# A change to a kernel

A Trainium2 kernel in raw Bass. Each change is traced through the code before it is run; then its result is given, and at the end why.

## The inputs

From the reference program:

~~~python
kernel_name = 'mk_vit_tower_cls_d4_tok_img768_r4_af86bf'
~~~

The reference program's inputs, by name, type and shape:

~~~text
x: float32 [64, 64, 64, 3]
cls_tok: float32 [1, 1, 192]
L0_tok_W: float32 [768, 192]
L0_tok_b: float32 [192]
L0_tok_pos_emb: float32 [16, 192]
L0_attn_qkv_w: float32 [576, 192]
L0_attn_qkv_b: float32 [576]
L0_attn_proj_w: float32 [192, 192]
L0_attn_proj_b: float32 [192]
L0_attn_q_norm_w: float32 [16]
L0_attn_k_norm_w: float32 [16]
L0_ffn_norm1_w: float32 [192]
L0_ffn_w_qkv: float32 [192, 1152]
L0_ffn_w_out: float32 [768, 192]
L0_ffn_norm2_w: float32 [192]
L0_ffn_w_router: float32 [192, 16]
L0_ffn_w_gate_up: float32 [16, 192, 768]
L0_ffn_w_down: float32 [16, 384, 192]
L1_attn_A_real: float32 [192, 64]
L1_attn_A_imag: float32 [192, 64]
L1_attn_B_mat: float32 [192, 64]
L1_attn_C_mat: float32 [192, 64]
L1_attn_log_delta: float32 [192]
L1_ffn_w1: float32 [768, 192]
L1_ffn_b1: float32 [768]
L1_ffn_alpha_w1: float32 [768]
L1_ffn_alpha_a1: float32 [192]
L1_ffn_w2: float32 [192, 768]
L1_ffn_b2: float32 [192]
L1_ffn_alpha_w2: float32 [192]
L1_ffn_alpha_a2: float32 [768]
L2_attn_qkv_w: float32 [576, 192]
L2_attn_qkv_b: float32 [576]
L2_attn_qkv_B: float32 [576, 192]
L2_attn_proj_w: float32 [192, 192]
L2_attn_proj_b: float32 [192]
L2_attn_proj_B: float32 [192, 192]
L2_ffn_moe0_W1: float32 [192, 768]
L2_ffn_moe0_b1: float32 [768]
L2_ffn_moe0_W2: float32 [768, 192]
L2_ffn_moe0_b2: float32 [192]
L2_ffn_A1_W: float32 [5, 192, 768]
L2_ffn_A1_b: float32 [5, 768]
L2_ffn_A2_W: float32 [5, 768, 192]
L2_ffn_A2_b: float32 [5, 192]
L2_ffn_G_W: float32 [6, 192, 2]
L2_ffn_mids: int32 [64]
L3_attn_sp_w: float32 [16, 192]
L3_attn_sp_b: float32 [16]
L3_attn_in_w: float32 [576, 192]
L3_attn_in_b: float32 [576]
L3_attn_out_w: float32 [192, 192]
L3_attn_out_b: float32 [192]
L3_attn_qw: float32 []
L3_ffn_Wg: float32 [192, 4]
L3_ffn_bg: float32 [4]
L3_ffn_W1: float32 [4, 192, 768]
L3_ffn_b1: float32 [4, 768]
L3_ffn_W2: float32 [4, 768, 192]
L3_ffn_b2: float32 [4, 192]
~~~

## The kernel

This version passes the check below. Parts that the changes do not touch are left out, as marked.

~~~python
from contextlib import ExitStack
import numpy as np
import concourse.bass as bass
from concourse import mybir
from concourse.alu_op_type import AluOpType as ALU
F32 = mybir.dt.float32
BF16 = mybir.dt.bfloat16
I32 = mybir.dt.int32
U32 = mybir.dt.uint32
ACT = mybir.ActivationFunctionType
AX_X = mybir.AxisListType.X
B = 64
NP = 16
N = NP + 1
T = B * N
D = 192
HD = 96
# ... lines 18 to 20 left out
NC = 4
IC = B // NC
CW = IC * N
# ... lines 24 to 33 left out
QH = 12
EARLY = 6
KVH = 3
WD = 64
# ... lines 38 to 50 left out
    def sb(self, name, shape, dt=F32):
        return self.ctx.enter_context(self.nc.sbuf_tensor(name, shape, dt))
    def keep_sem(self, name):
        return self.ctx.enter_context(self.nc.semaphore(name))
    def sem(self, name):
        self.of_stage.append(self.nc.alloc_semaphore(name))
        return self.of_stage[-1]
# ... lines 58 to 60 left out
    def idle_products(self, n, bank, width=512):
        for _ in range(n):
            self.nc.tensor.matmul(self.ps[bank][:, 0:width], self.ident, self.con[:, 0:width], start=True, stop=True)
# ... lines 64 to 79 left out
def chunk(ap3, c):
    return ap3[:, :, c * CW:(c + 1) * CW]
class Norm:
    def __init__(self, env, name, x, done, counts, var_banks=(1,) * NC, left=0):
        self.env, self.x, self.done, self.counts, self.var_banks = env, x, done, counts, list(var_banks)
        self.mean_bank, self.kept = 0, NC - left
        new_sem = env.handed_sem if left else env.sem
# ... lines 87 to 92 left out
        self.ready = new_sem(name + "_x_ready")
    def mean(self, pe, c):
# ... lines 95 to 100 left out
        if c < self.kept:
            pe.wait_ge(self.done, self.counts[c])
        nc, env = self.env.nc, self.env
# ... lines 104 to 107 left out
        nc, env = self.env.nc, self.env
# ... lines 109 to 111 left out
    def square(self, act, c):
        nc, env = self.env.nc, self.env
# ... lines 114 to 116 left out
        nc.scalar.activation(env.sq[:, c % 2], chunk(self.x, c), ACT.Square).then_inc(self.squared, 1)
    def var(self, pe, c):
        nc, env = self.env.nc, self.env
# ... lines 120 to 127 left out
    def rstd(self, act, c):
        nc, env = self.env.nc, self.env
        act.wait_ge(self.var_ready, c + 1)
        if c >= 2:
            act.wait_ge(self.ready, c - 1)
# ... lines 133 to 135 left out
    def scale(self, dve, c):
        nc, env = self.env.nc, self.env
        dve.wait_ge(self.rstd_ready, c + 1)
        nc.vector.tensor_tensor(chunk(self.x, c), chunk(self.x, c), env.rs[:, c % 2, None, :].broadcast_to([HD, 2, CW]),
                                ALU.mult).then_inc(self.ready, 1)
    def overlapped(self, first, second, engine, start, stop=NC, begun=False):
# ... lines 142 to 147 left out
class Weights:
    def __init__(self, env, region, name, dram):
        self.env, self.region, self.name, self.dram = env, region, name, dram
        self.allocate()
    def sb(self, n, shape, dt=F32):
        return self.region.enter_context(self.env.nc.sbuf_tensor(f"{self.name}_{n}", shape, dt))
    def sem(self, n):
        return self.env.keep_sem(f"{self.name}_{n}")
class NarrowWeights(Weights):
    def allocate(self):
        self.wqkv, self.wo = self.sb("wqkv", [HD, 2, 3 * D]), self.sb("wo", [HD, 2, D])
        self.w_in, self.wo_in = self.sem("w_in"), self.sem("wo_in")
# ... lines 160 to 162 left out
            self.gate_in = self.sem("gate_in")
    def load(self, sp):
        sp.dma_start(self.wqkv[:], self.dram["wqkv"]).then_inc(self.w_in, 16)
        sp.dma_start(self.wo[:], self.dram["wo"]).then_inc(self.wo_in, 16)
        if "wsp" in self.dram:
            sp.dma_start(self.wsp[:], self.dram["wsp"]).then_inc(self.wo_in, 16)
# ... lines 169 to 180 stand in the diff
        self.w1, self.w2 = self.sb("w1", [128, NF, D]), self.sb("w2", [HD, 2, FF])
        self.r1, self.r2 = self.sb("r1", [128, NF, D], BF16), self.sb("r2", [HD, 2, FF], BF16)
        self.inverse = self.sb("inverse", [128, NF + 2])
        self.m1r, self.m2r = self.sb("m1r", [128, D]), self.sb("m2r", [128, FF])
        self.q1, self.q2 = self.sb("q1", [HD, 2, FF], BF16), self.sb("q2", [128, NF, D], BF16)
        self.mean1, self.mean2, self.inv1, self.inv2 = (self.sb(n, [128, 1]) for n in ("mean1", "mean2", "inv1", "inv2"))
        self.s1, self.s2 = self.sb("s1", [128, NF]), self.sb("s2", [HD, 2])
        self.limit, self.low, self.high = (self.sb(n, [128, 1]) for n in ("limit", "low", "high"))
        self.w_in, self.m_in = self.sem("w_in"), self.sem("m_in")
    def load(self, sp):
        d = self.dram
        sp.dma_start(self.w1[:], d["w1"]).then_inc(self.w_in, 16)
        sp.dma_start(self.w2[:], d["w2"]).then_inc(self.w_in, 16)
        sp.dma_start(self.m1r[:], d["aa1"].broadcast_to([128, D])).then_inc(self.m_in, 16)
        sp.dma_start(self.m2r[:], d["aa2"].broadcast_to([128, FF])).then_inc(self.m_in, 16)
class ClassWeights(Weights):
    PARTS = ((0, 1), (2, 3), (4,), (5,))
    def allocate(self):
        self.w1, self.w2 = self.sb("w1", [HD, 6, 2, FF]), self.sb("w2", [128, 6, FF // 128, D])
        self.gw = self.sb("gw", [HD, 2, NCLS, 2])
        self.gw_in, self.w_in = self.sem("gw_in"), [self.sem(f"w{i}_in") for i in range(6)]
    def load_part(self, sp, part):
        if part == 0:
            sp.dma_start(self.gw[:], self.dram["gw"]).then_inc(self.gw_in, 16)
        for i in self.PARTS[part]:
            w1d = self.dram["p1"] if i == 0 else self.dram["e1"][i - 1]
            w2d = self.dram["p2"] if i == 0 else self.dram["e2"][i - 1]
            sp.dma_start(self.w1[:, i], w1d.rearrange("(a p) f -> p a f", p=HD)).then_inc(self.w_in[i], 16)
            sp.dma_start(self.w2[:, i], w2d.rearrange("(j p) f -> p j f", p=128)).then_inc(self.w_in[i], 16)
class RouterWeights(Weights):
# ... lines 211 to 218 left out
    def load(self, sp):
        sp.dma_start(self.wr[:], self.dram["wr"]).then_inc(self.small_in, 16)
        if "bg" in self.dram:
            sp.dma_start(self.bg[:], self.dram["bg"].broadcast_to(self.bg.shape)).then_inc(self.small_in, 16)
            sp.dma_start(self.b2[:], self.dram["b2"].broadcast_to(self.b2.shape)).then_inc(self.small_in, 16)
class ExpertWeights(Weights):
    def allocate(self):
        up, down = self.dram["up"], self.dram["down"]
        self.E, rows = up.shape[0], up.shape[1]
        self.rows, self.loaded = rows, 48 if HD < rows < 128 else 32
        self.wu = self.sb("wu", [rows, self.E, *up.shape[2:]])
        self.wd = self.sb("wd", [128, self.E, down.shape[1] // 128, D])
        self.w_in = [self.sem(f"w{e}_in") for e in range(self.E)]
    def load_part(self, sp, part):
        self.load(sp, range(part, part + 1))
    def load(self, sp, some=None):
        for e in some or range(self.E):
            whole = HD if self.rows < 128 else 128
            sp.dma_start(self.wu[0:whole, e], self.dram["up"][e, 0:whole]).then_inc(self.w_in[e], 16)
            if self.rows > whole:
                sp.dma_start(self.wu[HD:, e], self.dram["up"][e, HD:]).then_inc(self.w_in[e], 16)
            sp.dma_start(self.wd[:, e], self.dram["down"][e].rearrange("(j p) f -> p j f", p=128)).then_inc(self.w_in[e], 16)
# ... lines 241 to 247 left out
class Response:
    def __init__(self, env, region, dram):
        nc = env.nc
        def sb(n, shape):
            return region.enter_context(nc.sbuf_tensor("response_" + n, shape, F32))
        self.env, self.prm_dram, self.steps = env, dram["prm"], 0
# ... lines 254 to 258 left out
        self.prm_in, self.dve_step, self.act_step, self.pool_step, self.ready = (
            env.keep_sem("response_" + n) for n in ("prm_in", "dve_step", "act_step", "pool_step", "ready"))
# ... lines 261 to 344 left out
    def on_pool(self, pool, part):
# ... lines 346 to 350 left out
        for i, at, n in (((0, 2, 1), (0, 3, 1), (1, 4, 2), (1, 6, 2)), ((2, 8, 4), (2, 12, 4), (3, 16, 1)))[part]:
# ... lines 352 to 357 left out
        if part == 1:
            pool.sem_inc(self.ready, 1)
    def sum_up(self, dve):
        dve.wait_ge(self.ready, 1)
        self.env.nc.vector.reduce_sum(self.env.taps[:], self.y[:], AX_X)
def stage_tokens(env, patches, w, pos, response, ahead=()):
    nc = env.nc
    with ExitStack() as ctx:
# ... lines 366 to 369 left out
        w_in, pos_in, zero_ready = env.sem("tok_w_in"), env.sem("tok_pos_in"), env.sem("zero_ready")
# ... lines 371 to 373 left out
        ln = Norm(env, "tok_ln", env.x, placed, [2 * (c + 1) for c in range(NC)], var_banks=(1, 2, 3, 1), left=1)
        block = ctx.enter_context(nc.Block())
        @block.sync
        def _(sp):
            sp.dma_start(ws[:], w).then_inc(w_in, 16)
# ... lines 379 to 387 left out
        def _(act):
# ... lines 389 to 391 left out
            act.dma_start(response.prm[:], response.prm_dram).then_inc(response.prm_in, 16)
# ... lines 393 to 401 left out
        def _(pe):
            pe.wait_ge(w_in, 16)
# ... lines 404 to 421 left out
        def _(dve):
# ... lines 423 to 428 left out
            for c in range(NC):
# ... lines 430 to 439 left out
                if c == 1:
                    response.first_power()
                    response.next_power(0)
                if c >= 2:
                    ln.scale(dve, c - 2)
                if c == 2:
                    response.next_power(1)
                    response.next_power(2)
            ln.scale(dve, NC - 2)
        @block.gpsimd
        def _(pool):
            pool.memset(zero[:], 0.0).then_inc(zero_ready, 1)
            pool.memset(env.ln_eps[:], LN_EPS)
# ... lines 453 to 459 stand in the diff
    with ExitStack() as ctx:
        def sb(n, shape, dt=F32):
            return ctx.enter_context(nc.sbuf_tensor(name + "_" + n, shape, dt))
        def sem(n):
            return env.sem(name + "_" + n)
        wqkv, wo, w_in, wo_in = weights.wqkv, weights.wo, weights.w_in, weights.wo_in
# ... lines 466 to 476 left out
        v_rows = nc.dram_tensor(name + "_v_rows", (NC, 2 * CW + 1, HD), F32).ap()
# ... lines 478 to 516 left out
        pt_ready, pt_evicted, ctx_ready, ct_scaled, ct_turned, ctx_evicted, added = (
            sem(n) for n in ("pt_ready", "pt_evicted", "ctx_ready", "ct_scaled", "ct_turned", "ctx_evicted", "added"))
        ln = Norm(env, name + "_ln", x, added, [2 * (c + 1) for c in range(NC)], var_banks=(0,) * NC, left=left)
# ... lines 520 to 526 left out
        NT = 4
        @block.sync
        def _(sp):
            def write_values(c):
                rows = v_rows[c, 0:2 * CW].rearrange("(a t) d -> t a d", a=2)
                for u in range(2):
                    sp.wait_ge(v_taken, 2 * c + 1)
                    sp.dma_start(rows[128 * u:128 * (u + 1)], vtok[:, c % 2, u * D:(u + 1) * D].rearrange("p (a d) -> p a d", a=2)).then_inc(v_written, 16)
                for a in range(2):
                    sp.wait_ge(v_taken, 2 * c + 2)
                    sp.dma_start(rows[256:CW, a], vtok[SLOT * (a + 1) - (CW - 256):SLOT * (a + 1), c % 2, 2 * D:2 * D + HD]).then_inc(v_written, 16)
# ... lines 538 to 548 left out
            write_values(0)
            sp.wait_ge(v_padded, 16)
            read_values(0)
            for c in range(NC):
                if c + 1 < NC:
                    write_values(c + 1)
# ... lines 555 to 560 stand in the diff
                pe.wait_ge(env.con_in, 16)
            def project(c, j, done, m):
                if c in carried:
                    pe.wait_ge(before.ready, c + 1)
                for a in range(2):
                    last = nc.tensor.matmul(ps[2 + m][0:HD, 0:CW], wqkv[:, a, j * D + m * HD:j * D + (m + 1) * HD],
                                            chunk(x, c)[:, a], start=a == 0, stop=a == 1)
                last.then_inc(done, 1)
            def project_k(c):
                for m in range(2):
                    if c >= 1:
                        pe.wait_ge(qk_evicted, NT * (c - 1) + 2 + m + 1)
                    project(c, 1, k_proj, m)
            def project_q(c, halves=(0, 1)):
                for m in halves:
                    pe.wait_ge(qk_evicted, NT * c + m + 1)
                    project(c, 0, q_proj, m)
            def values(c):
                if c in carried:
                    pe.wait_ge(before.ready, c + 1)
# ... lines 581 to 584 left out
                elif c >= 2 and rms:
                    pe.wait_ge(head_log, NT * c)
# ... lines 587 to 607 left out
            def head_mean_square(t):
                pe.wait_ge(head_sq, t + 1)
                if t >= NT and t % NT == 0:
                    pe.wait_ge(v_taken, 2 * min(t // NT + 1, NC))
# ... lines 612 to 616 left out
            def scores(g):
                c = g // GPC
                pe.wait_ge(qk_ready, NT * c + NT)
# ... lines 620 to 668 left out
            def weigh(g):
# ... lines 670 to 673 left out
                if g == G - 1:
                    pe.wait_ge(qk_evicted, NT * NC)
                elif g >= 1:
                    pe.wait_ge(ct_scaled, g)
                if g >= 1 and g % GPC == 0:
                    pe.wait_ge(added, 2 * (g // GPC - 1) + 1)
# ... lines 680 to 709 left out
            def project_out(c):
                pe.wait_ge(wo_in, 32 if quantum else 16)
                pe.wait_ge(ctx_evicted, 2 * GPC * (c + 1))
                for m in range(2):
                    to = ps[1 - m]
# ... lines 715 to 730 left out
            pe.wait_ge(w_in, 16)
# ... lines 732 to 758 left out
            for c in range(NC - 1):
# ... lines 760 to 790 left out
                if rms or quantum:
# ... lines 792 to 796 left out
                    else:
                        pe.wait_ge(qk_evicted, NT * NC)
# ... lines 799 to 826 left out
            if not left:
# ... lines 828 to 831 left out
                else:
                    pe.wait_ge(router.small_in, 48)
                    pe.wait_ge(ln.ready, L)
# ... lines 835 to 841 left out
        def _(act):
            pre = name
            def take(c, t):
                is_k, m = t < 2, t % 2
                n = NT * c + t
                act.wait_ge(k_proj if is_k else q_proj, 2 * c + m + 1)
                if c >= 2:
                    if is_k:
                        act.wait_ge(k_spread[m], c - 1)
                    else:
                        act.wait_ge(scored, GPC * (c - 1))
                dst = (k if is_k else q)[:, c % 2, m, 0:CW]
                bias = cols(env, pre + ("_kb" if is_k else "_qb"))[0:HD, m:m + 1]
                nc.scalar.activation(dst, ps[2 + m][0:HD, 0:CW], ACT.Identity, bias=bias).then_inc(qk_evicted, 1)
                if rms:
                    act.wait_ge(qk_evicted, n + 1)
                    if n >= 2:
                        act.wait_ge(head_ms, n - 1)
                    nc.scalar.activation(rsq[:, n % 2], dst, ACT.Square).then_inc(head_sq, 1)
# ... lines 861 to 1029 left out
        def _(pool):
# ... lines 1031 to 1042 left out
            for c in range(1, NC if rms else 0):
                pool.wait_ge(qk_ready, NT * c + 1)
# ... lines 1045 to 1050 left out
        def _(dve):
# ... lines 1052 to 1058 left out
            def spread_keys(c, a):
                dve.wait_ge(qk_ready, NT * c + a + 1)
# ... lines 1061 to 1065 left out
            def add(c):
                for m in range(2):
                    dve.wait_ge(o_proj, 2 * c + m + 1)
                    hc = chunk(env.h, c)[:, m]
                    V.scalar_tensor_tensor(hc, ps[1 - m][0:HD, 0:CW], ob[:, m:m + 1], hc,
                                           ALU.add, ALU.add).then_inc(added, 1)
# ... lines 1072 to 1194 left out
class Rms:
    def __init__(self, env, name, src, dst, w, bank, ready_src=None, per_chunk=1, early=False):
        self.bank = env.ps[bank]
        new_sem = env.handed_sem if early else env.sem
        self.env, self.src, self.dst, self.w, self.ready_src, self.per_chunk = env, src, dst, w, ready_src, per_chunk
# ... lines 1200 to 1203 left out
        self.ready = new_sem(name + "_ready")
    def square(self, act, c):
        nc, env = self.env.nc, self.env
# ... lines 1207 to 1210 left out
        nc.scalar.activation(self.sq[:, c % 2], chunk(self.src, c), ACT.Square).then_inc(self.squared, 1)
    def mean(self, pe, c):
        nc, env = self.env.nc, self.env
# ... lines 1214 to 1219 left out
    def factor(self, act, c):
        nc, env = self.env.nc, self.env
        act.wait_ge(self.mean_ready, c + 1)
        if c >= 2:
            act.wait_ge(self.ready, 2 * (c - 1))
# ... lines 1225 to 1227 left out
    def scale(self, dve, c):
        nc = self.env.nc
        dve.wait_ge(self.factor_ready, c + 1)
        for a in range(2):
            nc.vector.scalar_tensor_tensor(chunk(self.dst, c)[:, a], chunk(self.src, c)[:, a], self.w[0:HD, a:a + 1],
                                           self.rs[:, c % 2], ALU.mult, ALU.mult).then_inc(self.ready, 1)
def stage_wide_attention(env, name, weights, n1, before, router, ahead=()):
    nc = env.nc
    x, x2, ps = env.x, env.x2, env.ps
    JQ = QH // 2
    R = JQ * N
    KC = KVH * N
    KS = KVH * SLOT
    TQK = JQ + KVH
    NT = TQK + 1
    RB = 4
    ROUTED = 2 * CW // 128
    with ExitStack() as ctx:
        def sb(n, shape, dt=F32):
# ... lines 1247 to 1253 stand in the diff
        k = sb("k", [128, 2, KVH, CW])
        vtok = sb("vtok", [128, 2, 2 * D + HD])
        vt = sb("vt", [KS, 2, IC, WD])
        v_rows = nc.dram_tensor(name + "_v_rows", (NC, CW + 1, D), F32).ap()
        s = sb("s", [R, 2, GI, KC])
        mx = sb("mx", [R, 2, GI])
        sm = sb("sm", [R, 2, GI])
        p = sb("p", [R, 2, 2, GI, KVH, SLOT])
        pt = sb("pt", [KS, 2, 2, GI, R])
        cx = sb("cx", [128, 2, JQ, CW])
        rsq2, rrs2 = sb("rsq2", [HD, 2, 2, CW]), sb("rrs2", [HD, 2, CW])
        added = sem("added")
        L = NC - 1
        n1.bank, n1.ready_src = ps[0], before.ready
        before.mean_bank = before.var_banks[L] = 1
        n2 = Rms(env, name + "_n2", x, x2, cols(env, "n2w"), 1, added, 2)
        n2.sq, n2.rs = rsq2, rrs2
        zeroed, projected, taken, swapped, sin_done, cos_done, turned = (
            sem(n) for n in ("zeroed", "projected", "taken", "swapped", "sin_done", "cos_done", "turned"))
# ... lines 1273 to 1280 left out
        def _(sp):
            def write_values(c):
                sp.wait_ge(taken, NT * (c + 1))
# ... lines 1284 to 1286 left out
                    sp.dma_start(v_rows[c, 256:CW, m * HD:(m + 1) * HD],
                                 vtok[SLOT * (m + 1) - (CW - 256):SLOT * (m + 1), c % 2, 2 * D:2 * D + HD]).then_inc(v_written, 16)
            def read_values(c):
                sp.wait_ge(v_written, 64 * (c + 1))
                if c >= 2:
                    sp.wait_ge(filled, fill_of(GPC * (c - 1) - 1, 5) + 1)
# ... lines 1293 to 1324 stand in the diff
                            nc.tensor.matmul(to[:, u * D:(u + 1) * D], chunk(x2, c)[:, a, 128 * u:128 * (u + 1)], wv[:, a], start=a == 0, stop=a == 1)
                    for a in range(2):
                        for m in range(2):
                            last = nc.tensor.matmul(to[SLOT * m:SLOT * (m + 1), 2 * D:2 * D + HD], chunk(x2, c)[:, a, CW - SLOT:CW],
                                                    wv[:, a, m * HD:(m + 1) * HD], start=a == 0, stop=a == 1)
                last.then_inc(projected, 1)
            def scores(g):
                c = g // GPC
                pe.wait_ge(turned, TQK * (c + 1))
                if g >= 1:
                    pe.wait_ge(masked, g)
                for i in range(GI):
                    i16 = (g % GPC) * GI + i
                    for e in range(2):
                        last = nc.tensor.matmul(ps[4 + e][0:R, i * KC:(i + 1) * KC], q[e * WD:(e + 1) * WD, c % 2, i16, :],
# ... lines 1340 to 1346 left out
            def weigh(g, u):
# ... lines 1348 to 1350 left out
                if u < 4:
                    to, e = bank(g, u), u % 2
# ... lines 1353 to 1355 left out
                else:
                    j = u - 4
                    pe.wait_ge(moved, fill_of(g, 1 + 2 * j) + 1)
                    if u == 4 and g % GPC == 0:
                        pe.wait_ge(v_in[c % 2], 16 * KVH * (c // 2 + 1))
                    to = bank(g, u)
                    for i in range(4):
                        for e in range(2):
                            last = nc.tensor.matmul(to[e * WD:(e + 1) * WD, i * R:(i + 1) * R], vt[:, c % 2, (g % GPC) * GI + 4 * j + i, :],
                                                    pt[:, g % 2, e, 4 * j + i, :], start=True, stop=True)
                last.then_inc(filled, 1)
            def project_out(c, parts):
                pe.wait_ge(moved, fill_of(GPC * c + GPC - 1, 5) + 1)
                for m in parts:
                    if c + 1 < NC:
                        pe.wait_ge(taken, NT * (c + 2))
                    else:
                        pe.wait_ge(added, 2 * (c - 1) + m + 1)
                    for j in range(JQ):
# ... lines 1375 to 1389 stand in the diff
                if more:
                    project(c + 1, 0)
                else:
                    env.idle_products(1, 0)
                scores(2 * c + 1)
                if c >= 1:
# ... lines 1396 to 1403 stand in the diff
                    pe.wait_ge(router.small_in, 16)
# ... lines 1405 to 1413 stand in the diff
                for u in range(6):
# ... lines 1415 to 1422 stand in the diff
                project_out(c, (1,))
            env.idle_products(1, 6)
            n2.mean(pe, NC - 1)
            env.idle_products(2, 6)
        @block.scalar
        def _(act):
            def take(c, t):
                n = NT * c + t
                act.wait_ge(projected, n + 1)
                if t < TQK:
                    r = TQK * c + t
                    if r >= RB:
                        act.wait_ge(turned, r - RB + 1)
                    nc.scalar.activation(raw[:, r % RB], ps[2 + t % 2][:, 0:CW], ACT.Copy).then_inc(taken, 1)
                else:
                    if c >= 2:
                        act.wait_ge(v_written, 64 * (c - 1))
                    nc.scalar.activation(vtok[:, c % 2, 0:2 * D], ps[2 + t % 2][:, 0:2 * D], ACT.Copy)
                    nc.scalar.activation(vtok[0:2 * SLOT, c % 2, 2 * D:], ps[2 + t % 2][0:2 * SLOT, 2 * D:2 * D + HD], ACT.Copy).then_inc(taken, 1)
            def exponent(g):
                act.wait_ge(shifted, g + 1)
                nc.scalar.activation(s[:], s[:], ACT.Exp, scale=WD ** -0.5).then_inc(expd, 1)
            def move_weighed(g, u):
# ... lines 1446 to 1450 left out
                else:
# ... lines 1452 to 1454 left out
                    nc.scalar.activation(cx[:, c % 2, :, o:o + 4 * N].rearrange("p j (i n) -> p i j n", n=N),
                                         ps[6 + n % 2][:, 0:4 * R].rearrange("p (i j n) -> p i j n", i=4, j=JQ), ACT.Copy).then_inc(moved, 1)
            act.preload_act_table_set("natural_log_exp_and_others")
            for t in range(NT):
                take(0, t)
# ... lines 1460 to 1463 left out
            for c in range(NC):
                more = c + 1 < NC
                exponent(2 * c)
                if c >= 1:
                    n2.square(act, c - 1)
                if more:
                    take(c + 1, 0)
                if c + 2 < NC:
# ... lines 1472 to 1491 stand in the diff
        def _(pool):
            pool.memset(vt[:], 0.0).then_inc(zeroed, 1)
            def table(tab):
                return tab[:, None, :].broadcast_to([128, IC, N])
            def by_token(ap):
                return ap.rearrange("p (i n) -> p i n", n=N)
            def turn(c):
                for t in range(TQK):
                    r = TQK * c + t
                    pool.wait_ge(swapped, r + 1)
                    if c > 0:
                        nc.gpsimd.tensor_tensor(by_token(raw[:, r % RB]), by_token(raw[:, r % RB]), table(env.cos), ALU.mult).then_inc(cos_done, 1)
# ... lines 1504 to 1506 left out
            for c in range(NC):
                if c + 1 < NC:
                    turn(c + 1)
                pool.wait_ge(added, 2 * c + 2)
                nc.gpsimd.tensor_tensor(chunk(env.h, c), chunk(env.h, c), chunk(x, c), ALU.add).then_inc(h_added, 1)
            pool.wait_ge(h_added, NC)
        @block.vector
        def _(dve):
            def swap(c, t):
                r = TQK * c + t
                dve.wait_ge(taken, NT * c + t + 1)
                nc.vector.stream_shuffle(swp[:, r % RB], raw[:, r % RB], [i ^ 1 for i in range(32)]).then_inc(swapped, 1)
                if c == 0:
                    dve.wait_ge(swapped, r + 1)
                    nc.vector.tensor_tensor(raw[:, r % RB].rearrange("p (i n) -> p i n", n=N),
                                            ps[2 + t % 2][:, 0:CW].rearrange("p (i n) -> p i n", n=N),
                                            env.cos[:, None, :].broadcast_to([128, IC, N]), ALU.mult).then_inc(cos_done, 1)
            def turn(c, t):
                r = TQK * c + t
                dve.wait_ge(cos_done, r + 1)
# ... lines 1527 to 1532 left out
                else:
                    nc.vector.tensor_tensor(k[:, c % 2, t - JQ], raw[:, r % RB], swp[:, r % RB], ALU.add).then_inc(turned, 1)
# ... lines 1535 to 1567 left out
            for c in range(NC):
                more = c + 1 < NC
# ... lines 1570 to 1589 left out
                for m in range(2):
# ... lines 1591 to 1594 left out
                    nc.vector.tensor_tensor(xc, ps[2 + m][0:HD, 0:CW], xc, ALU.add).then_inc(added, 1)
            n2.scale(dve, NC - 1)
            dve.wait_ge(n2.ready, 2 * NC)
def stage_routed_ffn(env, name, router, experts, src, E, K, TL, norm_out, load_experts=False, out=None):
    nc = env.nc
    ps = env.ps
    top2 = K == 2
    RT = 128
    NR = -(-T // RT)
# ... lines 1604 to 1606 left out
    BW = 384
# ... lines 1608 to 1610 left out
    REST, KT = D - 128, 128 if top2 else HD
    assert 2 * TL >= (T * K + E * (HT - 1)) // HT and TL >= 6
    END = (TL - 1) % 2
    with ExitStack() as ctx:
        def sb(n, shape, dt=F32):
            return ctx.enter_context(nc.sbuf_tensor(name + "_" + n, shape, dt))
        def sem(n):
            return env.sem(name + "_" + n)
# ... lines 1619 to 1622 left out
        before = sb("before", [RT, NR + 1, E])
# ... lines 1624 to 1630 left out
        back, taken = sb("back", [RT, TL], U32), sb("taken", [RT, TL], U32)
# ... lines 1632 to 1637 left out
        if top2:
            share = sb("share", [RT, 2, NR])
            top8, at8, at = sb("top8", [RT, NR, 8]), sb("at8", [RT, NR, 8], U32), sb("at", [RT, K, NR])
# ... lines 1641 to 1660 left out
        small_in, w_in = router.small_in, experts.w_in
# ... lines 1662 to 1673 left out
        out_turned, added, ones_ready, summed = sem("out_turned"), sem("added"), sem("ones_ready"), sem("summed")
        ln = Norm(env, name + "_ln", env.x, added, [-(-(c + 1) * CW // RT) for c in range(NC)], var_banks=(1, 6, 7, 1), left=2 if norm_out else 0)
        assert ln.counts == [3, 5, 7, 9] and NR == 9
        block = ctx.enter_context(nc.Block())
        def rows(t):
# ... lines 1679 to 1693 left out
        def read_back(eng, k):
            for b in range(-(-NR // 2)):
                t, n = 2 * b, min(2, NR - 2 * b)
                at = AT + k * T + t * RT
                if rows(t) == RT:
                    eng.dma_start(yb[k][:, t:t + n], y_rows[at:at + n * RT, :].rearrange("(t p) d -> p t d", p=RT)).then_inc(y_back[b], 16)
                else:
                    eng.dma_start(yb[k][0:LAST, t], y_rows[at:at + LAST, :]).then_inc(y_back[b], 16)
        @block.sync
        def _(sp):
# ... lines 1704 to 1706 left out
            for e in range(min(E, FIRST)):
                sp.wait_ge(w_in[e], experts.loaded)
# ... lines 1709 to 1712 left out
            for e in range(FIRST, E + 1):
                if e < E:
                    experts.load(sp, range(e, e + 1))
                if e > FIRST:
                    sp.wait_ge(w_in[e - 1], experts.loaded)
# ... lines 1718 to 1723 left out
        def _(pe):
# ... lines 1725 to 1775 left out
            def up(i, p, e):
                pe.wait_ge(x_moved, i + 1)
                pe.wait_ge(up_copied, i + 1)
                if top2:
                    wait(pe, hid_ready, i - 1)
                    for u in range(2):
                        to, cut = ps[2 + 2 * p + u], slice(u * BW, (u + 1) * BW)
# ... lines 1783 to 1785 left out
                    for u in range(2):
                        to, rest = ps[2 + 2 * p + u], slice(u * REST, (u + 1) * REST)
                        nc.tensor.matmul(to[0:HT, 0:BW], xf[rest, p, 1, 0:HT], low_copy[p][rest], start=False, stop=True)
                        nc.tensor.matmul(to[HT:RT, 0:BW], xf[rest, p, 1, HT:RT], up_copy[p][rest, FN2:], start=False, stop=True).then_inc(up_ready, 1)
# ... lines 1790 to 1865 left out
        def _(act):
# ... lines 1867 to 1873 left out
            def rows_to_dram(b):
                act.wait_ge(xt_moved, (0 if top2 else PAIRS) + b + 1)
                t, w = 2 * b, min(2, NR - 2 * b)
                at = 1 + t * RT
# ... lines 1878 to 1964 left out
        def _(dve):
# ... lines 1966 to 2073 left out
            def copy_up(i, p):
                first = expert(i, 0) if top2 else None
# ... lines 2076 to 2151 left out
def stage_convolution(env, name, quant, before, ahead=()):
    nc = env.nc
    x, ps = env.x, env.ps
    x4 = x[:, :, :].rearrange("p a (b n) -> p a b n", n=N)
    J1 = 13
    LATE = (N - J1) * IC
    NF = FF // 128
    with ExitStack() as ctx:
        def sb(n, shape, dt=F32):
            return ctx.enter_context(nc.sbuf_tensor(name + "_" + n, shape, dt))
        def sem(n):
            return env.sem(name + "_" + n)
# ... lines 2164 to 2172 left out
        ln = Norm(env, name + "_ln", x, final, [2 * (c + 1) for c in range(NC)], var_banks=(1, 4, 5, 6))
# ... lines 2174 to 2181 left out
        def _(pe):
            def convolve(c, part=work):
                if c:
                    pe.wait_ge(before.ready, c + 1)
                for a, j in part:
                    pe.wait_ge(diag_ready, work.index((a, j)) + 1)
                    to = ps[4 + c][0:HD, 0:CW] if a == 0 else ps[4 + c][0:HD, CW:CW + LATE]
                    to = to.rearrange("p (b n) -> p b n", b=IC)[:, :, j - (0 if a == 0 else J1):]
# ... lines 2190 to 2343 left out
def stage_quantised_ffn(env, name, weights):
    nc = env.nc
    x, ps = env.x, env.ps
    NF = FF // 128
    HALF = NF // 2
    with ExitStack() as ctx:
        def sb(n, shape, dt=F32):
            return ctx.enter_context(nc.sbuf_tensor(name + "_" + n, shape, dt))
        def sem(n):
            return env.sem(name + "_" + n)
        q1, q2, inv1, inv2, s1, s2 = weights.q1, weights.q2, weights.inv1, weights.inv2, weights.s1, weights.s2
        low, high = weights.low, weights.high
# ... lines 2356 to 2360 left out
        up_ready, gelu_ready, down_ready, added = (sem(n) for n in ("up_ready", "gelu_ready", "down_ready", "added"))
        ln = Norm(env, name + "_ln", x, added, [2 * (c + 1) for c in range(NC)], var_banks=(3, 6, 7, 3), left=1)
# ... lines 2363 to 2439 left out
        def _(dve):
# ... lines 2441 to 2459 left out
            def add(c):
                dve.wait_ge(biased, 2 * (c + 1))
                for m in range(2):
                    dve.wait_ge(down_ready, 2 * c + m + 1)
                    hm = chunk(env.h, c)[:, m]
                    V.scalar_tensor_tensor(hm, ps[4 + m][0:HD, 0:CW], s2[:, m:m + 1], hm, ALU.mult, ALU.add).then_inc(added, 1)
# ... lines 2466 to 2484 left out
def stage_class_ffn(env, name, weights, before, ahead=()):
    nc = env.nc
    x, ps = env.x, env.ps
# ... lines 2488 to 2493 left out
    XW = NCLS * B
    with ExitStack() as ctx:
        def sb(n, shape, dt=F32):
            return ctx.enter_context(nc.sbuf_tensor(name + "_" + n, shape, dt))
        def sem(n):
            return env.sem(name + "_" + n)
        w1, w2, gw, gw_in, w_in = weights.w1, weights.w2, weights.gw, weights.gw_in, weights.w_in
# ... lines 2501 to 2511 left out
        ln = Norm(env, name + "_ln", x, pair_added, [4] * NC, var_banks=(1, 4, 5, 6))
        L = NC - 1
        before.var_banks[L] = 1
# ... lines 2515 to 2523 left out
        def _(pe):
            def up(s, part=range(NF)):
                if s:
                    pe.wait_ge(before.ready, NC)
# ... lines 2528 to 2542 left out
            pe.wait_ge(w_in[0], 32)
# ... lines 2544 to 2559 left out
            for e, (member, pos) in enumerate(ups):
                pe.wait_ge(w_in[1 + e], 32)
# ... lines 2562 to 2571 left out
            for member in (1, 0):
                for m in range(2):
                    for e, (mem, pos) in enumerate(downs):
                        if mem != member:
                            continue
                        to = ps[4 + 2 * member + m][0:HD, 0:XW].rearrange("p (n b) -> p n b", b=B)[:, pos]
# ... lines 2578 to 2619 left out
        def _(pool):
            pool.wait_ge(before.ready, NC)
# ... lines 2622 to 2662 left out
def halves(v):
    return np.ascontiguousarray(np.moveaxis(np.asarray(v).reshape(2, HD, *np.shape(v)[1:]), 0, 1))
# ... lines 2665 to 2671 left out
def pack_columns(parts):
    out, at = [], 0
# ... lines 2674 to 2682 left out
def constants():
# ... lines 2684 to 2707 left out
    NR = -(-T // 128)
# ... lines 2709 to 2718 left out
def build(nc, d, out, con_at, con_n):
    ctx = ExitStack()
    with ctx:
        env = Env(nc, ctx)
        env.h = env.sb("h", [HD, 2, T])
        env.h4 = env.h[:, :, :].rearrange("p a (b n) -> p a b n", n=N)
        env.whole = [env.sb("x", [128, 2, T]), env.sb("x2", [128, 2, T])]
        env.x, env.x2 = (w[0:HD] for w in env.whole)
        env.taps = env.sb("taps", [HD, 2, N])
        env.sq = env.sb("ln_sq", [HD, 2, 2, CW])
        env.rs = env.sb("ln_rs", [HD, 2, CW])
        env.ln_eps = env.sb("ln_eps", [128, 1])
        env.rms_eps = env.sb("rms_eps", [128, 1])
        env.vec = env.sb("vec", [128, d["vec"].shape[1]])
        env.vec_dram = d["vec"]
        env.vec_in = env.keep_sem("vec_in")
        env.con = env.sb("con", [128, con_n])
        env.con_dram = d["con"]
        env.con_in = env.keep_sem("con_in")
# ... lines 2738 to 2740 left out
        env.mean_w, env.head_mask, env.head_mean, env.ident = con("mean_w", HD), con("head_mask", HD), con("head_mean", HD), con("ident", 128)
        env.ones, env.image_mask, env.conj = con("ones", 128), con("image_mask", 128), con("conj", 128)
        env.slot_sum = con("slot_sum", 128)
        env.earlier, env.valid, env.tile_no = con("earlier", 128), con("valid", 128), con("tile_no", 128)
        env.row_no, env.slot_no, env.expert_no = con("row_no", 128), con("slot_no", 128), con("expert_no", 128)
        env.lane_no = con("lane_no", 128)
        env.same_tile, env.same_expert = con("same_tile", 128), con("same_expert", 128)
        env.x_rows = {"moe": nc.dram_tensor("moe_x_rows", (1 + T, D), F32).ap(),
                      "f3": nc.dram_tensor("f3_x_rows", (1 + T, 2 * D), F32).ap()}
        env.y_rows = nc.dram_tensor("y_rows", (MOE_TILES * 128 + 2 * T, D), F32).ap()
        env.row_zero = env.keep_sem("row_zero")
        env.cos, env.sin, env.causal = con("cos", 128), con("sin", 128), con("causal", QH // 2 * N)
        env.psall = ctx.enter_context(nc.psum_tensor("banks", [128, 8, 512], F32))
        env.ps = [env.psall[:, i, :] for i in range(8)]
# ... lines 2755 to 2757 left out
        with ExitStack() as region:
            env.sq2 = region.enter_context(nc.sbuf_tensor("rms_sq", [HD, 2, 2, CW], F32))
            env.rs2 = region.enter_context(nc.sbuf_tensor("rms_rs", [HD, 2, CW], F32))
            a0, g0 = NarrowWeights(env, region, "a0", of("a0")), WideWeights(env, region, "g0", of("g0"))
            response = Response(env, region, of("s1"))
            last = stage_tokens(env, d["patches"], d["tok_w"], d["tok_pos"], response, ahead=[a0, g0, moe_router])
# ... lines 2764 to 2770 stand in the diff
        with ExitStack() as region:
            experts = ExpertWeights(env, region, "moe", of("moe"))
            last = stage_routed_ffn(env, "moe", moe_router, experts, env.x2, NE, 2, MOE_TILES, norm_out=True, load_experts=True)
            env.end_stage()
        with ExitStack() as region:
            a2, a3 = NarrowWeights(env, region, "a2", of("a2")), NarrowWeights(env, region, "a3", of("a3"))
            with ExitStack() as inner:
                f1 = QuantisedWeights(env, inner, "f1", of("f1"))
                stage_convolution(env, "s1", f1, last, ahead=[a2])
# ... lines 2780 to 2788 left out
            with ExitStack() as inner:
                f3_router = RouterWeights(env, inner, "f3_router", of("f3"))
                f3 = ExpertWeights(env, inner, "f3", of("f3"))
                stage_narrow_attention(env, "a3", a3, quantum=True, ahead=[f3_router, f3], router=f3_router)
# ... lines 2793 to 2795 left out
def prepare(inp):
    g = {k: np.asarray(v) for k, v in inp.items()}
    x = g["x"].reshape(NC, IC, 4, 16, 4, 16, 3)
    px = x.transpose(3, 5, 6, 0, 1, 2, 4).reshape(KP, 128, NC, IC * NP)
    a = {"patches": np.ascontiguousarray(px.transpose(2, 1, 0, 3)),
         "tok_w": np.ascontiguousarray(g["L0_tok_W"].reshape(KP, 128, D).transpose(1, 0, 2)),
         "tok_pos": halves(g["L0_tok_pos_emb"].T)}
# ... lines 2803 to 2811 stand in the diff
    w = g["L0_ffn_w_gate_up"]
    a["moe_up"] = np.ascontiguousarray(np.concatenate([w[:, 0:128], np.concatenate([w[:, 128:, 0:EF], w[:, 128:, EF:]], 1)], 2))
    a["moe_down"] = g["L0_ffn_w_down"]
    b = g["L0_attn_qkv_b"]
    a["s1_prm"] = np.ascontiguousarray(np.stack([halves(g["L1_attn_" + n]) for n in ("A_real", "A_imag", "B_mat", "C_mat")], 1))
    a["f1_w1"] = np.ascontiguousarray(g["L1_ffn_w1"].reshape(FF // 128, 128, D).transpose(1, 0, 2))
    a["f1_w2"] = halves(g["L1_ffn_w2"])
    for n, src in (("aa1", "alpha_a1"), ("aa2", "alpha_a2")):
        a["f1_" + n] = g["L1_ffn_" + src][None]
    a["a2_wqkv"], a["a2_wo"] = halves(g["L2_attn_qkv_w"].T), halves(g["L2_attn_proj_w"].T)
    a["f2_p1"], a["f2_p2"], a["f2_e1"], a["f2_e2"] = (g["L2_ffn_" + n] for n in ("moe0_W1", "moe0_W2", "A1_W", "A2_W"))
    a["f2_gw"] = halves(g["L2_ffn_G_W"].transpose(1, 0, 2))
    a["a3_wqkv"], a["a3_wo"] = halves(g["L3_attn_in_w"].T), halves(g["L3_attn_out_w"].T)
# ... lines 2825 to 2832 left out
    more = [("s1_ld", halves(g["L1_attn_log_delta"])), ("f1_b1", tiles(g["L1_ffn_b1"])), ("f1_aw1", tiles(g["L1_ffn_alpha_w1"])),
# ... lines 2834 to 2847 left out
    at, con_at = 0, {}
# ... lines 2849 to 2865 left out
~~~

## The check

Each version is built for the chip and then run in the instruction-level simulator with its race detector on. The run must end, and the outputs must be finite and agree with the reference within bounds. A version can fail by a data race, a semaphore race, a deadlock, NaN or inf, wrong values, a read of memory that it has not written, or a refusal by the build. The simulator fills memory that was never written with NaN and refuses most reads of bytes that still belong to an earlier tile.

## Change 1, to the kernel above

~~~diff
--- before.py
+++ after.py
@@ -169,12 +169,21 @@
             sp.dma_start(self.gate[:, 0:1], self.dram["qw"].broadcast_to([128, 1])).then_inc(self.gate_in, 16)
 class WideWeights(Weights):
     def allocate(self):
-        self.wq, self.wk = self.sb("wq", [HD, 2, QH * WD]), self.sb("wk", [HD, 2, KVH * 2 * WD])
+        NB = QH // 2 + KVH
+        self.wqk = self.sb("wqk", [128, 128 * (NB + (NB + 1) // 2)])
+        self.x_high, self.x_low = self.env.whole[1][:, 0], self.sb("x_low", [128, 2, CW])
+        self.regrouped = self.sem("regrouped")
         self.wv, self.wo = self.sb("wv", [HD, 2, KVH * WD]), self.sb("wo", [128, QH // 2, D])
         self.w_in = self.sem("w_in")
     def load(self, sp):
-        for n, w in (("wq", self.wq), ("wk", self.wk), ("wv", self.wv), ("wo", self.wo)):
+        for n, w in (("wqk", self.wqk), ("wv", self.wv), ("wo", self.wo)):
             sp.dma_start(w[:], self.dram[n]).then_inc(self.w_in, 16)
+    def regroup(self, sp, norm, c):
+        x2, cut = self.env.x2, slice(c * CW, (c + 1) * CW)
+        sp.wait_ge(norm.ready, 2 * (c + 1))
+        sp.dma_start(self.x_high[HD:, cut], x2[0:128 - HD, 1, cut]).then_inc(self.regrouped, 16)
+        for u in range(2):
+            sp.dma_start(self.x_low[64 * u:64 * (u + 1), c % 2], x2[128 - HD:, 1, cut]).then_inc(self.regrouped, 16)
 class QuantisedWeights(Weights):
     def allocate(self):
         NF = FF // 128
@@ -453,7 +462,7 @@
             pool.memset(env.rms_eps[:], RMS_EPS).then_inc(eps_ready, 1)
             response.on_pool(pool, 0)
         return ln
-def stage_narrow_attention(env, name, weights, rms=False, quantum=False, response=None, ahead=(), before=None, left=0, first_rms=None, router=None):
+def stage_narrow_attention(env, name, weights, rms=False, quantum=False, response=None, ahead=(), before=None, left=0, first_rms=None, router=None, regroup=None):
     nc = env.nc
     x, ps = env.x, env.ps
     HP = HN + 1 if quantum else HN
@@ -555,6 +564,8 @@
                     read_values(c + 1)
                 for w in ahead:
                     w.load_part(sp, c)
+            if regroup is not None:
+                regroup(sp, ln, 0, 2)
         @block.tensor
         def _(pe):
             if name == "a0":
@@ -1247,7 +1258,7 @@
             return ctx.enter_context(nc.sbuf_tensor(name + "_" + n, shape, dt))
         def sem(n):
             return env.sem(name + "_" + n)
-        wq, wk, wv, wo, w_in = weights.wq, weights.wk, weights.wv, weights.wo, weights.w_in
+        wqk, wv, wo, w_in, regrouped = weights.wqk, weights.wv, weights.wo, weights.w_in, weights.regrouped
         raw = sb("raw", [128, RB, CW])
         swp = sb("swapped", [128, RB, CW])
         q = sb("q", [128, 2, IC, R])
@@ -1293,32 +1304,49 @@
                 for g in range(KVH):
                     sp.dma_start(vt[SLOT * g:SLOT * g + N + 1, c % 2],
                                  bass.AP(v_rows.tensor, c * (CW + 1) * D + g * WD, [[D, N + 1], [N * D, IC], [1, WD]])).then_inc(v_in[c % 2], 16)
+            weights.regroup(sp, n1, 1)
             sp.wait_ge(zeroed, 1)
             sp.dma_start(v_rows[:, CW:CW + 1].rearrange("c t d -> t c d"), vt[0:1, 0, 0:NC * KVH].rearrange("p (c g) d -> p c (g d)", c=NC)).then_inc(v_padded, 16)
             sp.wait_ge(v_padded, 16)
             for c in range(NC):
                 write_values(c)
                 read_values(c)
+                if c + 2 < NC:
+                    sp.wait_ge(projected, NT * (c + 1))
+                    weights.regroup(sp, n1, c + 2)
             for w in ahead:
                 w.load(sp)
         @block.tensor
         def _(pe):
             def project(c, t):
+                pair = t % 2 and t < TQK
                 if t == 0:
+                    pe.wait_ge(regrouped, 48 * (c + 1))
                     pe.wait_ge(n1.ready, 2 * (c + 1))
-                if t >= 2:
-                    pe.wait_ge(taken, NT * c + t - 1)
-                    if c == 0 and t - 2 < TQK:
-                        pe.wait_ge(cos_done, t - 1)
+                if pair and c >= 1:
+                    pe.wait_ge(taken, NT * c + t)
+                    if c >= 2 and t == 1:
+                        pe.wait_ge(added, 2 * (c - 2) + 2)
+                elif t >= 2 or pair:
+                    done = t if pair else t - 1
+                    pe.wait_ge(taken, NT * c + done)
+                    if t - 2 < TQK:
+                        pe.wait_ge(cos_done, done)
                 elif c == 1:
                     pe.wait_ge(taken, NT)
                 elif c >= 2:
                     pe.wait_ge(added, 2 * (c - 2) + t + 1)
                 to = ps[2 + t % 2]
                 if t < TQK:
-                    w, at = (wq, 128 * t) if t < JQ else (wk, 128 * (t - JQ))
-                    for a in range(2):
-                        last = nc.tensor.matmul(to[:, 0:CW], w[:, a, at:at + 128], chunk(x2, c)[:, a], start=a == 0, stop=a == 1)
+                    some = (t, t + 1) if pair else (t,)
+                    high, low = weights.x_high[:, c * CW:(c + 1) * CW], weights.x_low[:, c % 2]
+                    for n in some:
+                        nc.tensor.matmul(ps[2 + n % 2][:, 0:CW], wqk[:, 128 * n:128 * (n + 1)], high, start=True, stop=False)
+                    for u, n in enumerate(some):
+                        rows, at = slice(64 * u, 64 * (u + 1)), 128 * (TQK + (t + 1) // 2)
+                        last = nc.tensor.matmul(ps[2 + n % 2][:, 0:CW], wqk[rows, at:at + 128], low[rows], start=False, stop=True)
+                        if n < t + len(some) - 1:
+                            last.then_inc(projected, 1)
                 else:
                     for u in range(2):
                         for a in range(2):
@@ -1375,15 +1403,15 @@
                         last = nc.tensor.matmul(ps[2 + m][0:HD, 0:CW], wo[:, j, m * HD:(m + 1) * HD], cx[:, c % 2, j],
                                                 start=j == 0, stop=j == JQ - 1)
                     last.then_inc(out_ready, 1)
-            pe.wait_ge(w_in, 64)
-            for t in range(NT):
+            pe.wait_ge(w_in, 48)
+            for t in (0, 1, 3, 5, 7, TQK):
                 project(0, t)
                 if t == 1:
                     before.mean(pe, L)
-                if t == 4:
+                if t == 3:
                     before.var(pe, L)
                 if t >= 1:
-                    env.idle_products(1, 6, 256)
+                    env.idle_products(1, 6)
             scores(0)
             for c in range(NC):
                 more = c + 1 < NC
@@ -1396,8 +1424,6 @@
                     n2.mean(pe, c - 1)
                 if not more:
                     env.idle_products(3, 0)
-                if more:
-                    project(c + 1, 1)
                 if c + 2 < NC:
                     n1.mean(pe, c + 2)
                 if not more:
@@ -1405,9 +1431,9 @@
                     pe.wait_ge(n2.ready, 2 * (c - 1))
                 for u in range(6):
                     weigh(2 * c, u)
-                    if more:
-                        project(c + 1, 2 + u)
-                    elif u < ROUTED:
+                    if more and u % 2 == 0:
+                        project(c + 1, 1 + u)
+                    if not more and u < ROUTED:
                         env.route_early(pe, router, x2, 0, u, u + 1)
                 if not more:
                     pe.wait_ge(n2.ready, 2 * c)
@@ -1415,8 +1441,8 @@
                     if not more and ROUTED + u < EARLY:
                         env.route_early(pe, router, x2, 0, ROUTED + u, ROUTED + u + 1)
                     weigh(2 * c + 1, u)
-                    if more and 8 + u < NT:
-                        project(c + 1, 8 + u)
+                    if more and u < 2:
+                        project(c + 1, (7, TQK)[u])
                 project_out(c, (0,))
                 if more:
                     scores(2 * c + 2)
@@ -1472,20 +1498,22 @@
                     n1.square(act, c + 2)
                 if c >= 1:
                     n2.factor(act, c - 1)
-                if more:
-                    take(c + 1, 1)
                 if c + 2 < NC:
                     n1.factor(act, c + 2)
                 for u in range(6):
                     move_weighed(2 * c, u)
-                    if more:
+                    if more and u % 2 == 0:
+                        take(c + 1, 1 + u)
                         take(c + 1, 2 + u)
                     if u == 2:
                         exponent(2 * c + 1)
                 for u in range(6):
                     move_weighed(2 * c + 1, u)
-                    if more and 8 + u < NT:
-                        take(c + 1, 8 + u)
+                    if more and u == 0:
+                        take(c + 1, 7)
+                        take(c + 1, 8)
+                    if more and u == 1:
+                        take(c + 1, TQK)
             n2.square(act, NC - 1)
             n2.factor(act, NC - 1)
         @block.gpsimd
@@ -2764,7 +2792,8 @@
             env.end_stage()
             n1 = Rms(env, "g0_n1", env.x, env.x2, cols(env, "n1w"), 0, early=True)
             n1.sq, n1.rs = env.sq2, env.rs2
-            last = stage_narrow_attention(env, "a0", a0, rms=True, response=response, before=last, left=1, first_rms=n1)
+            last = stage_narrow_attention(env, "a0", a0, rms=True, response=response, before=last, left=1, first_rms=n1,
+                                          regroup=lambda sp, norm, first, n: g0.regroup(sp, n1, 0))
             env.end_stage()
             stage_wide_attention(env, "g0", g0, n1, last, moe_router)
             env.end_stage()
@@ -2803,9 +2832,13 @@
     a["a0_wqkv"] = halves(g["L0_attn_qkv_w"].T)
     a["a0_wo"] = halves(g["L0_attn_proj_w"].T)
     w = g["L0_ffn_w_qkv"]
-    a["g0_wq"] = halves(w[:, 0:QH * WD])
-    wk = w[:, QH * WD:(QH + KVH) * WD].reshape(D, KVH, 1, WD)
-    a["g0_wk"] = halves(np.broadcast_to(wk, (D, KVH, 2, WD)).reshape(D, KVH * 2 * WD))
+    wk = np.broadcast_to(w[:, QH * WD:(QH + KVH) * WD].reshape(D, KVH, 1, WD), (D, KVH, 2, WD))
+    wqk = np.concatenate([w[:, 0:QH * WD], wk.reshape(D, KVH * 2 * WD)], 1)
+    low = np.zeros((2, D - 128, KVH * 2 * WD // 128 + QH // 2 + 1, 128), np.float32)
+    low[0, :, 0], wl = wqk[128:, 0:128], wqk[128:, 128:].reshape(D - 128, -1, 2, 128)
+    low[0, :, 1:1 + wl.shape[1]], low[1, :, 1:1 + wl.shape[1]] = wl[:, :, 0], wl[:, :, 1]
+    low = low[:, :, 0:1 + wl.shape[1]].reshape(128, -1)
+    a["g0_wqk"] = np.ascontiguousarray(np.concatenate([wqk[0:128], low], 1))
     a["g0_wv"] = halves(w[:, (QH + KVH) * WD:])
     a["g0_wo"] = np.ascontiguousarray(g["L0_ffn_w_out"].reshape(QH // 2, 128, D).transpose(1, 0, 2))
     a["moe_wr"] = halves(g["L0_ffn_w_router"])
~~~

### Trace

1. Hunks in order.
   - WideWeights: `wq`/`wk` become `wqk` [128, 1792]. It adds `x_high` (a view of `env.whole[1]`), `x_low` [128, 2, CW], the semaphore `regrouped`, and `regroup` with three DMAs of 16 each.
   - Narrow attention: a `regroup` argument, called at the end of the sync stream.
   - Wide sync: `regroup(1)` at the start, `regroup(c + 2)` in the loop.
   - Wide tensor: `project` does odd tiles in pairs over banks 2 and 3; new waits; a new schedule; `w_in` 48.
   - Wide scalar: `take` moved into pairs.
   - `build`: a lambda giving chunk 0 to the a0 stage.
   - `prepare`: `g0_wqk` replaces two arrays.

2. Shapes and weights. NB = 6 + 3 = 9, so 9 + 5 = 14 blocks of 128 give 1792 columns. In `prepare`, `wl` is [64, 4, 2, 128]. Slot 0 holds block 0 in the top half, and slots 1..4 hold blocks 1,3,5,7 on top and 2,4,6,8 below. `at = 128 * (TQK + (t + 1) // 2)` gives slot 0 for t=0, slot 1 for t=1 and slot 4 for t=7. Rows 64u pick n = t + u. The weights match.

3. Activations. Feature a*96+p sits at `x2[p, a]`. `x_high[HD:]` receives `x2[0:32, 1]`, features 96..127. `x_low` gets `x2[32:96, 1]`, features 128..191, on both halves. The high contraction covers 0..127 and the low one 128..191. Row starts 0 and 64 are legal. The values are right.

4. Does memory hold? Old wq+wk took 6144 + 3072 = 9216 bytes per partition. New: 7168 + 2176 = 9344 bytes. Growth is 128 bytes.

5. PSUM. For t=1, the high products go to banks 3 and 2, then a low product to each. Each bank sees start=True, then start=False, on one engine in queue order. The two low products use different row tiles but different banks, which is what the Trainium skill's PSUM page asks. `projected` is incremented once for n=t inside the loop and once by the closing `last.then_inc(projected, 1)`, so ten per chunk still holds.

6. Bank release, c=0. t=1 waits taken 1 and cos_done 1, so tile 0 has left bank 2. t=3 waits 3 and 3, covering tiles 1 and 2. t=7 waits 7 and 7. t=9 is no pair; it waits 8 and 8, and bank 3's last owner was tile 7. At c=1, t=0 waits `taken, NT`; `scores(0)` ran earlier and waited `turned, TQK`, covering the vector engine's PSUM reads. At c=1, t=1, taken 11 covers tile 9 of chunk 0 in bank 3. At c=2, t=0 waits added 1 and t=1 waits added 2, releasing banks 2 and 3 from `project_out(0)`. At c=3 the values are 3 and 4. No collision shows.

7. `x_low` reuse. Chunk 2 writes slot 0 after `sp.wait_ge(projected, NT * (c + 1))` = 10, when all of chunk 0 has completed. Chunk 3 waits 20. And `n2.scale(c)` overwriting `x2` while a regroup reads it? It follows `added`, which follows `project_out(c)`, behind the tensor engine's `regrouped` wait for chunk c. Ordered.

8. Deadlock in the moved projections? `take(c+1, 1)` now follows `move_weighed(2c, 0)`, and `project(c+1, 1)` follows `weigh(2c, 0)`. Scalar order 0; 1,2; 3,4; 5,6; 7,8; 9 matches tensor order 0,1,3,5,7,9. A cycle would arise if the vector stream did `swap(c+1, 1)` before finishing the probabilities of group 2c. The vector loop lines 1570 to 1589 are left out, so this stays undecided. On sync, `regroup(2)` waits n1.ready 6; `n1.mean(pe, 2)` stands after `project(1, 0)` and before the weighs, and nothing before it needs a later sync action. No cycle is visible.

9. Start-up. `before.mean` follows the pair (1,2) and `before.var` follows the pair (3,4), the latter the same tile count as formerly at t=4. `w_in` has three loads, 48. `idle_products(1, 6)` is full width in bank 6, as the default elsewhere.

10. The semaphore `regrouped`: can increments of a later chunk satisfy a wait for an earlier one? The tensor engine waits `regrouped, 48 * (c + 1)`. For the wait of 96, chunk 2's DMAs need n1.ready 6, hence `n1.mean(pe, 2)`, which follows `project(1, 0)` and so that very wait. Likewise 144 is passed before `n1.mean(pe, 3)` lets chunk 3 start. Those two close.

11. The wait of 48 is different. Chunk 0's three DMAs are issued at the end of a0 and no printed line waits for them there. Sync then reaches `weights.regroup(sp, n1, 1)`, first in its wide-stage stream apart from definitions, guarded only by `n1.ready` ≥ 4. Does that guard follow the tensor wait of 48? The wide tensor stream is printed around its main sequence and holds `n1.mean` only for c + 2, so the mean for chunk 1 is not made after `project(0, 0)` there; it belongs to the earlier stage. Unless a hidden vector line scales chunk 1 after a swap of chunk 0, readiness 4 does not depend on the wait.

12. With both sets in flight, six DMAs add to one counter. The Trainium skill's DMA page says DMAs on one queue do not complete in issue order, that each engine's last descriptor posts its own +1, and that two in-flight DMAs sharing a semaphore can meet a wait early. Chunk 1's increments can then lift the count to 48 while part of chunk 0 is missing. By contrast `v_in[c % 2]` is split by parity for such overlap. `env.end_stage` is left out; if it drained outstanding DMAs, the fault would close, but no printed line does so.

13. Weighing. Arithmetic, banks and slot reuse hold. The exposed place is `pe.wait_ge(regrouped, 48)` against chunk 1's `then_inc(self.regrouped, 16)`. A semaphore race is the forecast, with the hidden stage end and the hidden vector order as the ways it may pass, and a vector-order deadlock as the lesser alternative.

Verdict before the run: it fails with a semaphore race (chance of passing: 45 in 100).

### Result

The version failed with a semaphore race.

~~~text
SemaphoreRace: PE (I-1676) waits for semaphore $106 g0_regrouped >= 48, which can be met by SP (I-463) (incremented it to 16), SP (I-464) (incremented it to 32), SP (I-465) (incremented it to 48) and also by SP (I-1618) (incremented it to 64), SP (I-1619) (incremented it to 80), SP (I-1620) (incremented it to 96): on hardware the wait may pass after either.
~~~

## Trying a fix

Steps 11 and 12 found this. PE's `g0_regrouped` wait of 48 counts chunk 0's SP I-463 to I-465; chunk 1's I-1618 to I-1620, which reach 96, are unordered against both. SP must wait for 48 before `weights.regroup(sp, n1, 1)`. Step 10 covers chunks 2 and 3.

~~~diff
--- before.py
+++ after.py
@@ -1305,4 +1305,5 @@
                     sp.dma_start(vt[SLOT * g:SLOT * g + N + 1, c % 2],
                                  bass.AP(v_rows.tensor, c * (CW + 1) * D + g * WD, [[D, N + 1], [N * D, IC], [1, WD]])).then_inc(v_in[c % 2], 16)
+            sp.wait_ge(regrouped, 48)
             weights.regroup(sp, n1, 1)
             sp.wait_ge(zeroed, 1)
~~~

The new wait places chunk 1's increments after the three that PE counts, and chunk 0's copies need nothing later in the wide stage, so it adds no cycle. Counts and space stay the same. The remaining risk is a fault that the first one hid: the left-out vector loop may swap tile 1 of the next chunk before it finishes the current probabilities, which would deadlock. A pass is the likelier outcome. Chance of passing: 80 in 100.

The patched version passed the check.

The run confirms that the added SP wait removes the race and closes no cycle; the patched version was not run on a chip. It cures the fault: chunk 1's copies are issued only after all three of chunk 0's have landed. It gives up the overlap of those two sets, and holds the sync stream's later work behind the same wait. The three-copy regroup, the paired projections and the new schedule all stay.

## Why change 1 failed

The rule is in the Trainium skill's DMA page: DMAs of one queue may finish out of order, and two in flight on one semaphore can fill each other's count. By that rule a chip could read stale `x_high` or `x_low`; not run.

Before the change the projections read `x2` directly. For that data they waited only for `n1.ready`, which the vector engine raises in order, and no DMA stood between.

The trace in hindsight. The forecast was right. Steps 11 and 12 decided it. Step 10's closing of 96 and 144 stands: the patched version adds no wait for those counts and passes.

Recounted: 9216 and 9344 bytes, ten `projected` per chunk, waits 48, 96, 144, 192.

Steps 8, 11 and 12 leaned on left-out lines. For step 12, the message shows that the hidden `env.end_stage` did not order the two sets as the checker sees them. For step 8, the deadlock doubt falls: the patched version keeps the same projection order and ends in the simulator.

To carry over. When a change issues the next buffer's DMAs before the consumer has waited for the current ones, check that the two sets use separate semaphores, or that the later issue follows either the earlier wait or the landing of the DMAs which that wait counts.
